# A change to a kernel

A Trainium2 kernel in raw Bass. Each change is traced through the code before it is run; then its result is given, and at the end why.

## The inputs

The reference program's inputs, by name, type and shape:

~~~text
x: float32 [8, 512, 512]
ctx_1024: float32 [8, 512, 512]
mask_BxSxS2_fk0: float32 [8, 512, 512]
L0_xattn_weights: float32 [512, 512]
L0_xattn_bias: float32 [512]
L0_ffn_weight_q: int8 [512, 512]
L0_ffn_weight_scale: float32 [512]
L0_ffn_bias: float32 [512]
~~~

## The kernel

This version passes the check below. Parts that the changes do not touch are left out, as marked.

~~~python
from contextlib import ExitStack
import concourse.bass as bass
from concourse import mybir
F32 = mybir.dt.float32
F32R = mybir.dt.float32r
BF16 = mybir.dt.bfloat16
I8 = mybir.dt.int8
I32 = mybir.dt.int32
ALU = mybir.AluOpType
ACT = mybir.ActivationFunctionType
AX_X = mybir.AxisListType.X
P = 128
D = 512
NT = D // P
BLOCK = 32
QUADS = P // BLOCK
# ... lines 17 to 19 left out
PER_BATCH = ROWS // P
# ... lines 21 to 25 left out
BODY = 2 * PER_BATCH
PHASE = PER_BATCH
HEAD = -PER_BATCH
LOOP_FIRST = PER_BATCH
# ... lines 30 to 36 stand in the diff
HALF = D // 2
def exists(base, n):
    return not isinstance(base, int) or 0 <= base + n < TILES
def last_batch(base):
    return isinstance(base, int) and base == TAIL
def slot(n, ring):
    return (PHASE + n) % ring
def wait_count(eng, sem, base, n):
    if isinstance(base, int):
        if base + n > 0:
            eng.wait_ge(sem, base + n)
# ... lines 48 to 57 stand in the diff
    with eng.Fori(0, LOOPS) as pair:
        base = eng.snap(pair * BODY + LOOP_FIRST)
# ... lines 60 to 63 left out
def xattn_ffn_kernel(nc, x, ctx_rows, mask, weights, attn_bias, weight_q, weight_scale, ffn_bias, out):
    x_rows = x.rearrange("b s d -> (b s) d")
    ctx_flat = ctx_rows.rearrange("b s d -> (b s) d")
    mask_rows = mask.rearrange("b q k -> (b q) k")
    out_rows = out.rearrange("b s d -> (b s) d")
    with ExitStack() as stack:
        def sb(name, shape, dt=F32):
            return stack.enter_context(nc.sbuf_tensor(name, shape, dt))
        def bank(name):
            return stack.enter_context(nc.psum_tensor(name, [P, D], F32))
        def sem(name):
            return stack.enter_context(nc.semaphore(name))
        def sems(name, n):
            return [sem(f"{name}{i}") for i in range(n)]
        identity = sb("identity", [P, P])
        identity16 = sb("identity16", [P, P], BF16)
        ones = sb("ones", [P, P])
# ... lines 81 to 89 stand in the diff
        attn_bias_wide = sb("attn_bias_wide", [P, NT, P])
        attn_bias_hi = sb("attn_bias_hi", [P, NT, P], F32R)
        attn_bias_lo = sb("attn_bias_lo", [P, NT, P], F32R)
        bias_w = sb("bias_w", [P, D])
        wq_words = sb("wq_words", [P, NT, D // 4], I32)
        wq_rows = sb("wq_rows", [P, NT, D], BF16)
        wq_t = sb("wq_t", [P, NT, D], BF16)
# ... lines 97 to 109 stand in the diff
        x1 = sb("x1", [P, 2, D])
        x1_plus = sb("x1_plus", [P, 2, D])
        x1_neg = sb("x1_neg", [P, 2, D])
        x1_round = sb("x1_round", [P, 2, D])
        x1_int = sb("x1_int", [P, 2, D], BF16)
        xq_t = sb("xq_t", [P, 2, NT, P], BF16)
        ffn_out = sb("ffn_out", [P, 2, D])
        out_tile = sb("out_tile", [P, 2, D])
        ct_hi = sb("ct_hi", [P, 2, NT, ROWS], F32R)
        ct_lo = sb("ct_lo", [P, 2, NT, ROWS], F32R)
        vw_hi = sb("vw_hi", [P, 2, PER_BATCH, D], F32R)
        vw_lo = sb("vw_lo", [P, 2, PER_BATCH, D], F32R)
        stats1 = sb("stats1", [P, 4, 6])
# ... lines 123 to 130 stand in the diff
        stats2 = sb("stats2", [P, 4, 6])
        meanvar2 = sb("meanvar2", [P, 4, 2])
# ... lines 133 to 143 left out
        ps_xt = bank("ps_xt")
# ... lines 145 to 150 left out
        first_ct_banks = [ps_ct, ps_vw, ps_pt, ps_attn]
        first_vw_banks = [ps_vw, ps_attn, ps_ut, ps_ffn]
# ... lines 153 to 159 stand in the diff
        first_ctx_loaded = sems("first_ctx_loaded", PER_BATCH)
        w_loaded = sems("w_loaded", NT)
# ... lines 162 to 164 left out
        ffn_bias_loaded = sem("ffn_bias_loaded")
        fills_done = sem("fills_done")
# ... lines 167 to 172 stand in the diff
        bias_hi_ready = sem("bias_hi_ready")
        bias_lo_ready = sem("bias_lo_ready")
        bias_w_done = sem("bias_w_done")
        bias_w_ready = sem("bias_w_ready")
        wq_rows_ready = sem("wq_rows_ready")
# ... lines 178 to 184 stand in the diff
        pt_done = sem("pt_done")
        attn_done = sem("attn_done")
        ut_done = sem("ut_done")
        ffn_done = sem("ffn_done")
        stats1_ready = sem("stats1_ready")
        meanvar1_ready = sem("meanvar1_ready")
# ... lines 191 to 198 stand in the diff
        ct_lo_ready = sem("ct_lo_ready")
        vw_hi_ready = sem("vw_hi_ready")
# ... lines 201 to 207 left out
        x_plus_ready = sem("x_plus_ready")
        x1_ready = sem("x1_ready")
# ... lines 210 to 233 left out
        def col(tile, n):
            k = slot(n, 4)
            return tile[:, k:k + 1]
        def batch_of(n):
            return slot(n, BODY) // PER_BATCH
        def is_tile(base, n, tile):
            return isinstance(base, int) and base + n == tile
        def ffn_bank(base, n):
            return ps_scores if is_tile(base, n, LAST - 1) else ps_ffn
        def half_of(h):
            return slice(h * HALF, (h + 1) * HALF)
        def flat(ap):
            return ap.rearrange("p t d -> p (t d)")
        block = stack.enter_context(nc.Block())
        @block.sync
# ... lines 249 to 259 stand in the diff
            for t in range(PER_BATCH):
                sp.dma_start(ctx_in[:, t, :], ctx_flat[t * P:(t + 1) * P, :]).then_inc(first_ctx_loaded[t], 16)
            for t in range(NT):
# ... lines 263 to 270 stand in the diff
                sp.dma_start(attn_bias_col[:, :], attn_bias.rearrange("(p t) -> p t", t=NT)) \
                    .then_inc(attn_bias_loaded, 16)
# ... lines 273 to 278 stand in the diff
                sp.dma_start(wscale_wide[:, :], weight_scale.rearrange("(a d) -> a d", a=1).to_broadcast([P, D])) \
                    .then_inc(wscale_loaded, 16)
# ... lines 281 to 295 stand in the diff
                    load_mask(row + n * P, slot(n, 4))
                if is_tile(base, d, 0):
                    load_ffn_constants()
                n = d - 4
                if is_tile(base, n, LAST):
                    for h in range(2):
                        sp.wait_ge(last_out_ready, h + 2)
                        sp.dma_start(out_rows[LAST * P:TILES * P, half_of(h)], last_out[:, half_of(h)]) \
                            .then_inc(last_stored, 16)
                elif exists(base, n):
                    if is_tile(base, n, LAST - 1):
                        sp.wait_ge(last_out_ready, 1)
                    else:
                        wait_count(sp, out_ready, base, n + 1)
# ... lines 310 to 314 left out
            with sp.Fori(0, LOOPS) as pair:
                base = sp.snap(pair * BODY + LOOP_FIRST)
                row = sp.snap(pair * (BODY * P) + LOOP_FIRST * P)
# ... lines 318 to 321 left out
            sp.wait_ge(out_stored[0], 16 * (TILES // 2))
            sp.wait_ge(out_stored[1], 16 * (TILES // 2 - 1))
            sp.wait_ge(last_stored, 2 * 16)
        @block.tensor
        def _(pe):
# ... lines 327 to 329 left out
            def transpose4(bank_, src, done, eye=identity):
                for t in range(NT):
                    last = nc.tensor.transpose(bank_[:, t * P:(t + 1) * P], src[:, t * P:(t + 1) * P], eye[:, :])
                last.then_inc(done, 1)
            def product3(bank_, lhs_hi, lhs_lo, rhs_hi, rhs_lo, done, before=None):
                for t in range(NT):
# ... lines 336 to 339 left out
                    last = nc.tensor.matmul(bank_, lhs_lo(t), rhs_hi(t), start=False, stop=(t == NT - 1))
                last.then_inc(done, 1)
            def first_scores():
                for h in range(2):
# ... lines 344 to 354 left out
                    pe.wait_ge(xt_lo_ready, 1)
                    done = pass_(xt_lo, ct_hi, last=True)
                done.then_inc(scores_done, 1)
            def ctx_times_w(base, n, bank_):
                j = slot(n, PER_BATCH)
                half = batch_of(n)
                product3(bank_[:, :], lambda t: ct_hi[:, half, t, j * P:(j + 1) * P],
                         lambda t: ct_lo[:, half, t, j * P:(j + 1) * P],
                         lambda t: w_hi[:, t, :], lambda t: w_lo[:, t, :], vw_done,
                         before=(lambda t: pe.wait_ge(w_lo_ready, t + 1)) if is_tile(base, n, 0) else None)
# ... lines 365 to 369 left out
            def turn_ffn_weights():
                pe.wait_ge(identity16_ready, 1)
                pe.wait_ge(wq_rows_ready, 1)
                for i in range(NT):
                    into = (ps_ut, ps_ffn)[i // 2][:, :].bitcast(BF16)
                    for o in range(NT):
                        at = (i % 2) * D + o * P
                        last = nc.tensor.transpose(into[:, at:at + P], wq_rows[:, o, i * P:(i + 1) * P],
                                                   identity16[:, :])
                    if i % 2:
                        last.then_inc(wq_t_done, 1)
            pe.wait_ge(ones_ready, 1)
            warm_up(ps_ffn, WARM_UPS)
            pe.wait_ge(identity_ready, 1)
# ... lines 384 to 390 stand in the diff
                                               ctx_in[:, t, :].rearrange("p (c t) -> p t c", t=NT)[:, i, :],
                                               identity[:, :])
                last.then_inc(first_ct_done, 1)
            def step(base, d):
                if is_tile(base, d, 0):
# ... lines 396 to 398 left out
                elif exists(base, d):
                    k = slot(d, 2)
                    half = batch_of(d)
                    wait_count(pe, xt_lo_ready, base, d + 1)
                    if slot(d, PER_BATCH) == 0:
                        wait_count(pe, ct_lo_ready, base, d + PER_BATCH)
# ... lines 405 to 415 stand in the diff
                    else:
                        wait_count(pe, x1_int_ready, base, n + 1)
                    wait_count(pe, xq_t_ready, base, n)
                    if is_tile(base, n, 0):
                        pe.wait_ge(wq_t_ready, 2)
                    transpose4(ps_ut[:, :].bitcast(BF16), x1_int[:, slot(n, 2), :], ut_done, identity16)
                def attend(n):
# ... lines 423 to 427 left out
                    wait_count(pe, x1_ready, base, n)
                    if is_tile(base, n, 0):
                        pe.wait_ge(bias_w_ready, 1)
# ... lines 431 to 439 left out
                def feed_forward(n):
                    wait_count(pe, xq_t_ready, base, n + 1)
                    if is_tile(base, n, LAST):
                        for h in range(2):
                            for t in range(NT):
                                last = nc.tensor.matmul(last_ffn_banks[h][:, 0:HALF], xq_t[:, slot(n, 2), t, :],
# ... lines 446 to 450 left out
                    for t in range(NT):
                        last = nc.tensor.matmul(ffn_bank(base, n)[:, :], xq_t[:, slot(n, 2), t, :], wq_t[:, t, :],
# ... lines 453 to 484 left out
                if exists(base, d + 4):
                    n = d + 4
                    wait_count(pe, ct_lo_ready, base, n + 1)
                    wait_count(pe, vw_lo_ready, base, n if not is_tile(base, n, PER_BATCH) else d + 1)
                    ctx_times_w(base, n, ps_vw)
                if is_tile(base, d, 1):
# ... lines 491 to 493 left out
        def _(act):
            def split_ctx(n, whole):
# ... lines 496 to 525 stand in the diff
                    wait_count(act, ffn_done, base, n - 1)
                    nc.scalar.activation(flat(xq_t[:, slot(n, 2), :, :]), ps_ut[:, :].bitcast(BF16)[:, 0:D],
                                         ACT.Copy).then_inc(xq_t_ready, 1)
                def round_integers(n):
                    wait_count(act, neg_gain_ready, base, n + 1)
                    nc.scalar.activation(x1_round[:, slot(n, 2), :], x1_neg[:, slot(n, 2), :], ACT.Identity,
                                         bias=round_magic[:, 0:1], scale=col(neg_gain, n)).then_inc(x1_round_ready, 1)
                    wait_count(act, x1_round_ready, base, n + 1)
# ... lines 534 to 548 stand in the diff
                if exists(base, d - 2) and not late:
                    clear_integers(d - 2)
                if exists(base, d + 2):
                    normalise(base, d + 2)
                if is_tile(base, d, 0):
# ... lines 554 to 556 left out
                    nc.scalar.activation(attn_bias_hi[:, :, :], attn_bias_wide[:, :, :],
                                         ACT.Copy).then_inc(bias_hi_ready, 1)
                if exists(base, d):
                    wait_count(act, pt_done, base, d + 1)
                    nc.scalar.activation(flat(pt_hi[:, slot(d, 2), :, :]), ps_pt[:, :],
                                         ACT.Copy).then_inc(pt_hi_ready, 1)
                if late:
                    clear_integers(d - 2)
                if is_tile(base, d, 0):
# ... lines 566 to 568 left out
                    nc.scalar.activation(bias_w[:, :], ps_attn[:, :], ACT.Copy).then_inc(bias_w_ready, 1)
                if exists(base, d - 1) and not is_tile(base, d - 1, LAST):
                    n = d - 1
                    wait_count(act, meanvar2_ready, base, n + 1)
                    nc.scalar.activation(x1_neg[:, slot(n, 2), :], x1[:, slot(n, 2), :], ACT.Identity,
                                         bias=meanvar2[:, slot(n, 4), 0:1], scale=-1.0).then_inc(x1_neg_ready, 1)
# ... lines 575 to 578 left out
                if is_tile(base, d, 1):
                    for i in range(2):
                        act.wait_ge(wq_t_done, i + 1)
                        nc.scalar.activation(flat(wq_t[:, 2 * i:2 * i + 2, :]), (ps_ut, ps_ffn)[i][:, :].bitcast(BF16),
                                             ACT.Copy).then_inc(wq_t_ready, 1)
            run_steps(act, step)
        @block.vector
# ... lines 586 to 605 stand in the diff
                lo_part(vw_lo[:, batch_of(n), j, :], bank_[:, :], vw_hi[:, batch_of(n), j, :], vw_lo_ready)
            def x_statistics(base, n):
                wait_dma(dve, x_loaded, base, n)
                nc.vector.bn_stats(stats1[:, slot(n, 4), :], x_in[:, slot(n, 8), :]).then_inc(stats1_ready, 1)
# ... lines 610 to 620 stand in the diff
                lo_part(w_lo[:, i, :], w_raw[:, i, :], w_hi[:, i, :], w_lo_ready)
            for t in range(1, 3):
                x_statistics(HEAD, PER_BATCH + t)
                x_mean_var(PER_BATCH + t)
            def step(base, d):
                def scale_ffn(n):
# ... lines 627 to 631 left out
                    nc.vector.scalar_tensor_tensor(out=ffn_out[:, slot(n, 2), :], in0=ffn_bank(base, n)[:, :],
                                                   scalar=col(x_scale, n), in1=wscale_wide[:, :], op0=ALU.mult,
                                                   op1=ALU.mult).then_inc(ffn_out_ready, 1)
# ... lines 635 to 638 left out
                def quantisation(n):
# ... lines 640 to 644 left out
                    nc.vector.tensor_scalar(col(q_range, n), col(abs_max, n), col(rstd2, n), QUANT_EPS,
                                            ALU.mult, ALU.max).then_inc(q_range_ready, 1)
                    wait_count(dve, q_range_ready, base, n + 1)
                    nc.vector.reciprocal(col(inv_range, n), col(q_range, n)).then_inc(inv_range_ready, 1)
                    nc.vector.tensor_scalar(col(x_scale, n), col(q_range, n), 1.0 / QMAX, None,
                                            ALU.mult).then_inc(x_scale_ready, 1)
                    wait_count(dve, inv_range_ready, base, n + 1)
                    nc.vector.tensor_scalar(col(neg_gain, n), col(inv_range, n), col(rstd2, n), -QMAX,
                                            ALU.mult, ALU.mult).then_inc(neg_gain_ready, 1)
                def residual_last():
                    n = LAST - TAIL
                    dve.wait_ge(x_plus_ready, TILES)
                    dve.wait_ge(inv_sum_ready, TILES)
                    dve.wait_ge(x1_plus_ready, TILES - 2)
# ... lines 659 to 665 stand in the diff
                                           x1[:, slot(n, 2), half_of(h)]).then_inc(last_stats2_ready, 1)
# ... lines 667 to 670 left out
                    nc.vector.tensor_scalar(x1_neg[:, slot(n, 2), :], x1[:, slot(n, 2), :],
                                            meanvar2[:, slot(n, 4), 0:1], -1.0,
                                            ALU.subtract, ALU.mult).then_inc(x1_neg_ready, 1)
                def round_last():
                    n = LAST - TAIL
                    dve.wait_ge(neg_gain_ready, TILES)
                    nc.vector.tensor_scalar(x1_round[:, slot(n, 2), :], x1_neg[:, slot(n, 2), :], col(neg_gain, n),
                                            ROUND_MAGIC, ALU.mult, ALU.add).then_inc(last_x1_round_ready, 1)
# ... lines 679 to 682 left out
                def add_up_last_but_one():
# ... lines 684 to 687 left out
                    nc.vector.tensor_tensor(out_tile[:, k, :], ffn_out[:, k, :], x1_plus[:, k, :],
                                            ALU.add).then_inc(last_out_ready, 1)
                def finish_last():
                    n = LAST - TAIL
                    dve.wait_ge(x1_plus_ready, TILES)
                    for h in range(2):
                        dve.wait_ge(last_ffn_done, h + 1)
                        nc.vector.scalar_tensor_tensor(out=last_out[:, half_of(h)], in0=last_ffn_banks[h][:, 0:HALF],
                                                       scalar=col(x_scale, n), in1=wscale_wide[:, half_of(h)],
                                                       op0=ALU.mult, op1=ALU.mult).then_inc(last_ffn_out_ready, 1)
# ... lines 698 to 709 stand in the diff
                    round_last()
# ... lines 711 to 715 left out
                if exists(base, d):
                    wait_count(dve, exp_ready, base, d + 1)
                    wait_dma(dve, mask_loaded, base, d)
                    nc.vector.tensor_tensor(probs[:, slot(d, 2), :], ps_scores[:, :], mask_in[:, slot(d, 4), :],
                                            ALU.mult).then_inc(probs_ready, 1)
                if exists(base, d + 3):
# ... lines 722 to 729 stand in the diff
                    dve.wait_ge(ones_ready, 1)
                    dve.wait_ge(attn_bias_loaded, 16)
                    for t in range(NT):
                        nc.vector.tensor_scalar(attn_bias_wide[:, t, :], ones[:, :], attn_bias_col[:, t:t + 1], None,
                                                ALU.mult).then_inc(bias_wide_ready, 1)
                    dve.wait_ge(bias_hi_ready, 1)
                    lo_part(attn_bias_lo[:, :, :], attn_bias_wide[:, :, :], attn_bias_hi[:, :, :], bias_lo_ready)
                if last_batch(base) and d > 0 and exists(base, d):
                    scale_ffn(d - 3)
                if is_tile(base, d - 1, LAST):
                    residual_last()
                elif exists(base, d - 1):
                    n = d - 1
                    wait_count(dve, attn_done, base, n + 1)
                    wait_count(dve, x_plus_ready, base, n + 1)
# ... lines 745 to 751 stand in the diff
                    wait_count(dve, x1_ready, base, n + 1)
                    nc.vector.bn_stats(stats2[:, slot(n, 4), :], x1[:, slot(n, 2), :]).then_inc(stats2_ready, 1)
                    wait_count(dve, stats2_ready, base, n + 1)
                if exists(base, d - 2) and not last_batch(base):
                    scale_ffn(d - 2)
                if exists(base, d - 1) and not is_tile(base, d - 1, LAST):
# ... lines 758 to 772 left out
        def _(pool):
            nc.gpsimd.memset(ones[:, :], 1.0).then_inc(ones_ready, 1)
            nc.gpsimd.memset(identity[:, :], 0.0).then_inc(fills_done, 1)
            nc.gpsimd.memset(minus_half[:, :], -0.5).then_inc(fills_done, 1)
# ... lines 777 to 782 stand in the diff
            nc.gpsimd.affine_select(out=identity[:, :], in_=identity[:, :], compare_op=ALU.not_equal, fill=1.0,
# ... lines 784 to 789 stand in the diff
                nc.gpsimd.tensor_tensor(scaled1[:, k, :], meanvar1[:, k, :], scale1[:, :],
                                        ALU.mult).then_inc(scaled1_ready, 1)
                wait_count(pool, scaled1_ready, base, n + 1)
# ... lines 793 to 803 stand in the diff
            nc.gpsimd.tensor_copy(flat(wq_rows[:, :, :]), flat(wq_words[:, :, :]).bitcast(I8)) \
                .then_inc(wq_rows_ready, 1)
            def step(base, d):
                def add_up(n):
                    wait_count(pool, ffn_out_ready, base, n + 1)
                    wait_count(pool, x1_plus_ready, base, n + 1)
                    if not isinstance(base, int) or base + n >= 2:
# ... lines 811 to 827 stand in the diff
                    wait_count(pool, ct_hi_ready, base, n + 1)
# ... lines 829 to 834 stand in the diff
                    nc.gpsimd.tensor_tensor(col(var_eps2, n), meanvar2[:, slot(n, 4), 1:2], eps2[:, :],
                                            ALU.add).then_inc(var_eps2_ready, 1)
                    wait_count(pool, var_eps2_ready, base, n + 1)
                    nc.gpsimd.tensor_tensor(col(rstd2, n), col(var_eps2, n), minus_half[:, :],
                                            ALU.pow).then_inc(rstd2_ready, 1)
                    if is_tile(base, n, 0):
                        pool.wait_ge(ffn_bias_loaded, 16)
                    into = x1_plus[:, slot(n, 2), :]
                    if is_tile(base, n, LAST):
                        into = last_x1_plus
                        pool.wait_ge(last_x1_ready, 2)
                    else:
                        wait_count(pool, x1_ready, base, n + 1)
                    nc.gpsimd.tensor_tensor(into, x1[:, slot(n, 2), :], ffn_bias_wide[:, :],
                                            ALU.add).then_inc(x1_plus_ready, 1)
# ... lines 850 to 876 left out
~~~

## The check

Each version is built for the chip and then run in the instruction-level simulator with its race detector on. The run must end, and the outputs must be finite and agree with the reference within bounds. A version can fail by a data race, a semaphore race, a deadlock, NaN or inf, wrong values, a read of memory that it has not written, or a refusal by the build. The simulator fills memory that was never written with NaN and refuses most reads of bytes that still belong to an earlier tile.

## Change 1, to the kernel above

~~~diff
--- before.py
+++ after.py
@@ -30,7 +30,7 @@
 LOOPS = (TILES - 2 * PER_BATCH) // BODY
 TAIL = LOOP_FIRST + LOOPS * BODY
 TAIL_STEPS = PER_BATCH + 2
-FILLS = 7
+FILLS = 8
 WARM_UPS = 7
 LAST_WARM_UPS = 5
 LAST = TILES - 1
@@ -48,10 +48,13 @@
     else:
         assert LOOP_FIRST + n > 0
         eng.wait_ge(sem, base + n)
-def wait_dma(eng, sems, base, n, dmas=1, skipped=0):
+def wait_dma(eng, sems, base, n):
     ring = len(sems)
-    uses = (PHASE + n) // ring + 1 - skipped
-    eng.wait_ge(sems[slot(n, ring)], base * (16 * dmas // ring) + (16 * uses - PHASE * (16 // ring)) * dmas)
+    uses = (PHASE + n) // ring + 1
+    eng.wait_ge(sems[slot(n, ring)], base * (16 // ring) + (16 * uses - PHASE * (16 // ring)))
+def wait_pair(eng, sems, base, n, skipped=0):
+    uses = (PHASE + n) // 4 + 1 - skipped
+    eng.wait_ge(sems[slot(n, 4) // 2], base * (4 * QUADS) + (16 * uses - 4 * PHASE) * QUADS)
 def run_steps(eng, step, tail_steps=TAIL_STEPS):
     for d in range(PER_BATCH, BODY):
         step(HEAD, d)
@@ -81,9 +84,10 @@
         minus_half = sb("minus_half", [P, 1])
         round_magic = sb("round_magic", [P, 1])
         scale1 = sb("scale1", [P, 2])
+        same_lane = sb("same_lane", [P, P])
+        own_block = sb("own_block", [P, QUADS, 2])
         eps1 = sb("eps1", [P, 1])
         eps2 = sb("eps2", [P, 1])
-        w_raw = sb("w_raw", [P, NT, D])
         w_hi = sb("w_hi", [P, NT, D], F32R)
         w_lo = sb("w_lo", [P, NT, D], F32R)
         attn_bias_col = sb("attn_bias_col", [P, NT])
@@ -97,13 +101,15 @@
         wscale_wide = sb("wscale_wide", [P, D])
         ffn_bias_wide = sb("ffn_bias_wide", [P, D])
         x_in = sb("x_in", [P, 8, D])
+        x_blocks = sb("x_blocks", [P, 4, D])
+        w_raw = x_blocks
         ctx_in = sb("ctx_in", [P, 4, D])
+        xt_raw = sb("xt_raw", [P, 2, NT, P])
         ct_raw = sb("ct_raw", [P, 2, NT, P])
         mask_in = sb("mask_in", [P, 4, D])
         x_norm = sb("x_norm", [P, 2, D])
         xt_hi = sb("xt_hi", [P, 2, NT, P], F32R)
         xt_lo = sb("xt_lo", [P, 2, NT, P], F32R)
-        x_plus = sb("x_plus", [P, 2, D])
         probs = sb("probs", [P, 2, D])
         pt_hi = sb("pt_hi", [P, 2, NT, P], F32R)
         pt_lo = sb("pt_lo", [P, 2, NT, P], F32R)
@@ -123,8 +129,9 @@
         meanvar1 = sb("meanvar1", [P, 4, 2])
         scaled1 = sb("scaled1", [P, 4, 2])
         var_eps1 = sb("var_eps1", [P, 4])
-        rstd1 = sb("rstd1", [P, 4])
-        shift1 = sb("shift1", [P, 4])
+        norm1 = sb("norm1", [P, 4, 2])
+        norm1_masked = sb("norm1_masked", [P, 2, QUADS, 2])
+        norm1_spread = sb("norm1_spread", [P, 2, QUADS, 2])
         neg_max = sb("neg_max", [P, 4])
         prob_sum = sb("prob_sum", [P, 4])
         inv_sum = sb("inv_sum", [P, 4])
@@ -153,7 +160,8 @@
         last_attn_banks = [ps_attn, ps_vw]
         last_ffn_banks = [ps_ct, ps_xt]
         x_loaded = sems("x_loaded", 8)
-        ctx_loaded = sems("ctx_loaded", 4)
+        x_blocks_loaded = sems("x_blocks_loaded", 2)
+        ctx_loaded = sems("ctx_loaded", 2)
         mask_loaded = sems("mask_loaded", 4)
         out_stored = sems("out_stored", 2)
         last_stored = sem("last_stored")
@@ -167,6 +175,8 @@
         ones_ready = sem("ones_ready")
         identity_ready = sem("identity_ready")
         identity16_ready = sem("identity16_ready")
+        own_block_ready = sem("own_block_ready")
+        same_lane_ready = sem("same_lane_ready")
         w_hi_ready = sem("w_hi_ready")
         w_lo_ready = sem("w_lo_ready")
         bias_wide_ready = sem("bias_wide_ready")
@@ -178,7 +188,8 @@
         wq_t_done = sem("wq_t_done")
         wq_t_ready = sem("wq_t_ready")
         scores_done = sem("scores_done")
-        xt_done = sem("xt_done")
+        first_xt_done = sem("first_xt_done")
+        spread_done = sem("spread_done")
         first_ct_done = sem("first_ct_done")
         ct_raw_ready = sem("ct_raw_ready")
         vw_done = sem("vw_done")
@@ -191,8 +202,11 @@
         scaled1_ready = sem("scaled1_ready")
         var_eps1_ready = sem("var_eps1_ready")
         rstd1_ready = sem("rstd1_ready")
-        shift1_ready = sem("shift1_ready")
+        norm1_ready = sem("norm1_ready")
+        norm1_masked_ready = sem("norm1_masked_ready")
+        norm1_spread_ready = sem("norm1_spread_ready")
         x_norm_ready = sem("x_norm_ready")
+        xt_raw_ready = sem("xt_raw_ready")
         xt_hi_ready = sem("xt_hi_ready")
         xt_lo_ready = sem("xt_lo_ready")
         ct_hi_ready = sem("ct_hi_ready")
@@ -249,11 +263,12 @@
         def _(sp):
             def load_x(tile, k):
                 sp.dma_start(x_in[:, k, :], x_rows[bass.ds(tile, P), :]).then_inc(x_loaded[k], 16)
-            def load_ctx(tile, k):
-                rows = ctx_flat[bass.ds(tile, P), :].rearrange("(a i) d -> i a d", a=QUADS)
+            def load_blocks(into, src, row, n, tiles, loaded):
+                k = slot(n, 4)
+                rows = src[bass.ds(row, tiles * P), :].rearrange("(a i) d -> i a d", i=BLOCK)
                 for b in range(QUADS):
-                    sp.dma_start(ctx_in[b * BLOCK:(b + 1) * BLOCK, k, :].rearrange("i (a c) -> i a c", a=QUADS),
-                                 rows[:, :, b * P:(b + 1) * P]).then_inc(ctx_loaded[k], 16)
+                    sp.dma_start(into[b * BLOCK:(b + 1) * BLOCK, k:k + tiles, :].rearrange("i t (a c) -> i (t a) c", a=QUADS),
+                                 rows[:, :, b * P:(b + 1) * P]).then_inc(loaded[k // 2], 16)
             def load_mask(tile, k):
                 sp.dma_start(mask_in[:, k, :], mask_rows[bass.ds(tile, P), :]).then_inc(mask_loaded[k], 16)
             load_x(0, 0)
@@ -263,8 +278,8 @@
                 sp.dma_start(w_raw[:, t, :], weights.rearrange("(p t) e -> p t e", t=NT)[:, t, :]) \
                     .then_inc(w_loaded[t], 16)
             load_x(1 * P, 1)
-            sp.wait_ge(first_ct_done, 1)
-            load_ctx(PER_BATCH * P, 0)
+            sp.wait_ge(first_ct_done, 2)
+            load_blocks(ctx_in, ctx_flat, PER_BATCH * P, PER_BATCH, 2, ctx_loaded)
             load_mask(0, 0)
             load_x(2 * P, 2)
             with nc.allow_non_contiguous_dma(reason="512 bias values, one per partition and chunk"):
@@ -273,6 +288,9 @@
             sp.dma_start(wq_words[:, :, :], weight_q.rearrange("(t p) i -> p t i", p=P)).then_inc(wq_loaded, 16)
             load_x(3 * P, 3)
             load_mask(1 * P, 1)
+            sp.wait_ge(w_lo_ready, NT)
+            load_blocks(x_blocks, x_rows, 1 * P, 1, 1, x_blocks_loaded)
+            load_blocks(x_blocks, x_rows, 2 * P, 2, 2, x_blocks_loaded)
             def load_ffn_constants():
                 sp.dma_start(ffn_bias_wide[:, :], ffn_bias.rearrange("(a d) -> a d", a=1).to_broadcast([P, D])) \
                     .then_inc(ffn_bias_loaded, 16)
@@ -281,15 +299,17 @@
             def step(base, d, row):
                 n = d + 4
                 if exists(base, n):
-                    wait_count(sp, x_norm_ready, base, n - 8 + 1)
-                    wait_count(sp, x_plus_ready, base, n - 8 + 1)
+                    wait_count(sp, x1_ready, base, n - 8 + 1)
                     load_x(row + n * P, slot(n, 8))
-                if exists(base, n) and not is_tile(base, n, PER_BATCH):
-                    if is_tile(base, d, 1) or is_tile(base, d, 2) or is_tile(base, d, 3):
-                        sp.wait_ge(first_ct_done, base + n - 4 + 1)
+                if n % 2 == 0 and exists(base, n):
+                    wait_count(sp, x_norm_ready, base, n - 4 + 2)
+                    load_blocks(x_blocks, x_rows, row + n * P, n, 2, x_blocks_loaded)
+                    if is_tile(base, n, PER_BATCH + 2):
+                        sp.wait_ge(first_ct_done, PER_BATCH)
                     else:
-                        wait_count(sp, ct_raw_ready, base, n - 4 + 1 - PER_BATCH)
-                    load_ctx(row + n * P, slot(n, 4))
+                        wait_count(sp, ct_raw_ready, base, n - 4 + 2 - PER_BATCH)
+                    if not is_tile(base, n, PER_BATCH):
+                        load_blocks(ctx_in, ctx_flat, row + n * P, n, 2, ctx_loaded)
                 n = d + 2
                 if exists(base, n):
                     wait_count(sp, probs_ready, base, n - 4 + 1)
@@ -384,7 +404,11 @@
             for t in range(PER_BATCH):
                 if t == PER_BATCH - 1:
                     pe.wait_ge(x_norm_ready, 1)
-                    transpose4(ps_xt, x_norm[:, 0, :], xt_done)
+                    for i in range(NT):
+                        last = nc.tensor.transpose(ps_xt[:, i * P:(i + 1) * P],
+                                                   x_norm[:, 0, :].rearrange("p (c t) -> p t c", t=NT)[:, i, :],
+                                                   identity[:, :])
+                    last.then_inc(first_xt_done, 1)
                 pe.wait_ge(first_ctx_loaded[t], 16)
                 for i in range(NT):
                     last = nc.tensor.transpose(first_ct_banks[t][:, i * P:(i + 1) * P],
@@ -405,11 +429,18 @@
                     wait_count(pe, probs_ready, base, d)
                     product3(ps_scores[:, :], lambda t: xt_hi[:, k, t, :], lambda t: xt_lo[:, k, t, :],
                              lambda t: ct_hi[:, half, t, :], lambda t: ct_lo[:, half, t, :], scores_done)
-                if exists(base, d + 1):
-                    n = d + 1
-                    wait_count(pe, x_norm_ready, base, n + 1)
-                    wait_count(pe, xt_lo_ready, base, n)
-                    transpose4(ps_xt, x_norm[:, slot(n, 2), :], xt_done)
+                def spread_norm(n):
+                    wait_count(pe, norm1_masked_ready, base, n)
+                    wait_count(pe, norm1_spread_ready, base, n - 1)
+                    nc.tensor.matmul(ps_xt[:, 0:2 * QUADS], same_lane[:, :],
+                                     norm1_masked[:, slot(n, 2), :, :].rearrange("p a c -> p (a c)"),
+                                     start=True, stop=True).then_inc(spread_done, 1)
+                if is_tile(base, d, 0):
+                    pe.wait_ge(xt_lo_ready, 1)
+                    pe.wait_ge(same_lane_ready, 2 * QUADS - 1)
+                    spread_norm(d + 1)
+                if exists(base, d + 2):
+                    spread_norm(d + 2)
                 def turn_integers(n):
                     if is_tile(base, n, LAST):
                         pe.wait_ge(last_x1_int_ready, 1)
@@ -496,30 +527,41 @@
                 j = slot(n, PER_BATCH)
                 nc.scalar.activation(ct_hi[:, batch_of(n), :, j * P:(j + 1) * P], whole,
                                      ACT.Copy).then_inc(ct_hi_ready, 1)
+            def normalise_first():
+                act.wait_ge(norm1_ready, 1)
+                nc.scalar.activation(x_norm[:, 0, :], x_in[:, 0, :], ACT.Identity, bias=norm1[:, 0, 1:2],
+                                     scale=norm1[:, 0, 0:1]).then_inc(x_norm_ready, 1)
             def normalise(base, n):
-                wait_count(act, shift1_ready, base, n + 1)
-                wait_count(act, xt_done, base, n - 1)
-                nc.scalar.activation(x_norm[:, slot(n, 2), :].rearrange("p (t c) -> p t c", t=NT),
-                                     x_in[:, slot(n, 8), :].rearrange("p (c t) -> p t c", t=NT), ACT.Identity,
-                                     bias=col(shift1, n), scale=col(rstd1, n)).then_inc(x_norm_ready, 1)
-            def split_x(base, n):
-                wait_count(act, xt_done, base, n + 1)
-                nc.scalar.activation(flat(xt_hi[:, slot(n, 2), :, :]), ps_xt[:, :], ACT.Copy).then_inc(xt_hi_ready, 1)
+                k = slot(n, 2)
+                wait_count(act, spread_done, base, n)
+                wait_count(act, x_norm_ready, base, n - 1)
+                nc.scalar.activation(norm1_spread[:, k, :, :].rearrange("p a c -> p (a c)"), ps_xt[:, 0:2 * QUADS],
+                                     ACT.Copy).then_inc(norm1_spread_ready, 1)
+                wait_count(act, norm1_spread_ready, base, n)
+                wait_pair(act, x_blocks_loaded, base, n)
+                wait_count(act, xt_raw_ready, base, n - 2)
+                for a in range(QUADS):
+                    last = nc.scalar.activation(x_norm[:, k, a * P:(a + 1) * P], x_blocks[:, slot(n, 4), a * P:(a + 1) * P],
+                                                ACT.Identity, bias=norm1_spread[:, k, a, 1:2],
+                                                scale=norm1_spread[:, k, a, 0:1])
+                last.then_inc(x_norm_ready, 1)
+            def split_x(n, whole):
+                nc.scalar.activation(flat(xt_hi[:, slot(n, 2), :, :]), whole, ACT.Copy).then_inc(xt_hi_ready, 1)
             def split_vw(base, n, bank_):
                 wait_count(act, vw_done, base, n + 1)
                 nc.scalar.activation(vw_hi[:, batch_of(n), slot(n, PER_BATCH), :], bank_[:, :],
                                      ACT.Copy).then_inc(vw_hi_ready, 1)
             for t in range(PER_BATCH):
                 if t == 1:
-                    normalise(HEAD, PER_BATCH)
+                    normalise_first()
                 if t == PER_BATCH // 2:
-                    split_x(HEAD, PER_BATCH)
+                    act.wait_ge(first_xt_done, 1)
+                    split_x(PER_BATCH, ps_xt[:, :])
                 act.wait_ge(first_ct_done, t + 1)
                 split_ctx(PER_BATCH + t, first_ct_banks[t][:, :].rearrange("p (t k) -> p t k", t=NT))
             for t in range(NT):
                 act.wait_ge(w_loaded[t], 16)
                 nc.scalar.activation(w_hi[:, t, :], w_raw[:, t, :], ACT.Copy).then_inc(w_hi_ready, 1)
-            normalise(HEAD, PER_BATCH + 1)
             def step(base, d):
                 def clear_integers(n):
                     wait_count(act, ut_done, base, n + 1)
@@ -534,15 +576,18 @@
                     wait_count(act, ut_done, base, n - 1)
                     nc.scalar.activation(x1_int[:, slot(n, 2), :], x1_round[:, slot(n, 2), :], ACT.Copy,
                                          bias=-ROUND_MAGIC).then_inc(x1_int_ready, 1)
+                if exists(base, d + 4):
+                    wait_count(act, ct_raw_ready, base, d + 4 + 1 - PER_BATCH)
+                    split_ctx(d + 4, ct_raw[:, slot(d + 4, 2), :, :])
                 if exists(base, d):
                     wait_count(act, neg_max_ready, base, d + 1)
                     nc.scalar.activation(ps_scores[:, :], ps_scores[:, :], ACT.Exp, bias=col(neg_max, d),
                                          scale=1.0, accum_out=col(prob_sum, d)).then_inc(exp_ready, 1)
+                if is_tile(base, d, 0):
+                    normalise(base, d + 1)
                 if exists(base, d + 1):
-                    split_x(base, d + 1)
-                if exists(base, d + 4):
-                    wait_count(act, ct_raw_ready, base, d + 4 + 1 - PER_BATCH)
-                    split_ctx(d + 4, ct_raw[:, slot(d + 4, 2), :, :])
+                    wait_count(act, xt_raw_ready, base, d + 1)
+                    split_x(d + 1, flat(xt_raw[:, slot(d + 1, 2), :, :]))
                 if last_batch(base) and d > 0 and not is_tile(base, d - 2, LAST):
                     round_integers(d - 2)
                 late = last_batch(base) and exists(base, d)
@@ -586,20 +631,25 @@
         def _(dve):
             def lo_part(lo, whole, hi, ready):
                 nc.vector.tensor_tensor(lo, whole, hi.bitcast(F32), ALU.subtract).then_inc(ready, 1)
-            def split_x(base, n):
+            def split_x(base, n, whole):
                 wait_count(dve, xt_hi_ready, base, n + 1)
-                lo_part(flat(xt_lo[:, slot(n, 2), :, :]), ps_xt[:, :], flat(xt_hi[:, slot(n, 2), :, :]), xt_lo_ready)
+                lo_part(flat(xt_lo[:, slot(n, 2), :, :]), whole, flat(xt_hi[:, slot(n, 2), :, :]), xt_lo_ready)
+            def turn_x(base, n):
+                wait_count(dve, x_norm_ready, base, n + 1)
+                wait_count(dve, xt_lo_ready, base, n - 1)
+                turn_blocks(xt_raw[:, slot(n, 2), :, :], x_norm[:, slot(n, 2), :], xt_raw_ready)
+            def turn_blocks(into, blocks, ready):
+                nc.vector.transpose(into.rearrange("p t (a i) -> p t a i", a=QUADS),
+                                    blocks.rearrange("p (a j t) -> p t a j", a=QUADS, t=NT)).then_inc(ready, 1)
             def split_first_ctx(t):
                 dve.wait_ge(ct_hi_ready, t + 1)
                 lo_part(ct_lo[:, batch_of(PER_BATCH + t), :, t * P:(t + 1) * P],
                         first_ct_banks[t][:, :].rearrange("p (t k) -> p t k", t=NT),
                         ct_hi[:, batch_of(PER_BATCH + t), :, t * P:(t + 1) * P], ct_lo_ready)
             def turn_ctx(base, n):
-                wait_dma(dve, ctx_loaded, base, n, dmas=QUADS, skipped=1)
+                wait_pair(dve, ctx_loaded, base, n, skipped=1)
                 wait_count(dve, ct_lo_ready, base, n - 1)
-                nc.vector.transpose(ct_raw[:, slot(n, 2), :, :].rearrange("p t (a i) -> p t a i", a=QUADS),
-                                    ctx_in[:, slot(n, 4), :].rearrange("p (a j t) -> p t a j", a=QUADS, t=NT)) \
-                    .then_inc(ct_raw_ready, 1)
+                turn_blocks(ct_raw[:, slot(n, 2), :, :], ctx_in[:, slot(n, 4), :], ct_raw_ready)
             def split_vw(base, n, bank_):
                 j = slot(n, PER_BATCH)
                 wait_count(dve, vw_hi_ready, base, n + 1)
@@ -610,11 +660,15 @@
                 wait_count(dve, stats1_ready, base, n + 1)
             def x_mean_var(n):
                 nc.vector.bn_aggr(meanvar1[:, slot(n, 4), :], stats1[:, slot(n, 4), :]).then_inc(meanvar1_ready, 1)
+            nc.vector.memset(own_block[:, :, :], 0.0).then_inc(own_block_ready, 1)
+            dve.wait_ge(own_block_ready, 1)
+            for a in range(QUADS):
+                nc.vector.memset(own_block[a * BLOCK:(a + 1) * BLOCK, a, :], 1.0).then_inc(own_block_ready, 1)
             x_statistics(HEAD, PER_BATCH)
             x_mean_var(PER_BATCH)
             for t in range(PER_BATCH):
                 if t == PER_BATCH // 2:
-                    split_x(HEAD, PER_BATCH)
+                    split_x(HEAD, PER_BATCH, ps_xt[:, :])
                 split_first_ctx(t)
             for i in range(NT):
                 dve.wait_ge(w_hi_ready, i + 1)
@@ -659,7 +713,7 @@
                     for h in range(2):
                         dve.wait_ge(last_attn_done, h + 1)
                         nc.vector.scalar_tensor_tensor(out=x1[:, slot(n, 2), half_of(h)], in0=last_attn_banks[h][:, 0:HALF],
-                                                       scalar=col(inv_sum, n), in1=x_plus[:, slot(n, 2), half_of(h)],
+                                                       scalar=col(inv_sum, n), in1=x_in[:, slot(n, 8), half_of(h)],
                                                        op0=ALU.mult, op1=ALU.add).then_inc(last_x1_ready, 1)
                         dve.wait_ge(last_x1_ready, h + 1)
                         nc.vector.bn_stats(last_stats2[:, h, :],
@@ -698,12 +752,14 @@
                         dve.wait_ge(last_ffn_out_ready, h + 1)
                         nc.vector.tensor_tensor(last_out[:, half_of(h)], last_out[:, half_of(h)],
                                                 last_x1_plus[:, half_of(h)], ALU.add).then_inc(last_out_ready, 1)
+                if exists(base, d + 4):
+                    turn_ctx(base, d + 4)
+                if exists(base, d + 1) and not is_tile(base, d, 0):
+                    turn_x(base, d + 1)
                 if exists(base, d):
                     wait_count(dve, scores_done, base, d + 1)
                     nc.vector.tensor_reduce(col(neg_max, d), ps_scores[:, :], AX_X, ALU.max,
                                             negate=True).then_inc(neg_max_ready, 1)
-                if exists(base, d + 4):
-                    turn_ctx(base, d + 4)
                 if last_batch(base) and d > 0:
                     quantisation(d - 2)
                 if is_tile(base, d - 2, LAST):
@@ -722,8 +778,10 @@
                     x_mean_var(d + 3)
                 if exists(base, d):
                     nc.vector.reciprocal(col(inv_sum, d), col(prob_sum, d)).then_inc(inv_sum_ready, 1)
+                if is_tile(base, d, 0):
+                    turn_x(base, d + 1)
                 if exists(base, d + 1):
-                    split_x(base, d + 1)
+                    split_x(base, d + 1, flat(xt_raw[:, slot(d + 1, 2), :, :]))
                 if is_tile(base, d, 0):
                     for t in range(2):
                         split_vw(base, d + t, first_vw_banks[t])
@@ -745,7 +803,7 @@
                     wait_count(dve, inv_sum_ready, base, n + 1)
                     wait_count(dve, x1_plus_ready, base, n - 1)
                     nc.vector.scalar_tensor_tensor(out=x1[:, slot(n, 2), :], in0=ps_attn[:, :], scalar=col(inv_sum, n),
-                                                   in1=x_plus[:, slot(n, 2), :], op0=ALU.mult,
+                                                   in1=x_in[:, slot(n, 8), :], op0=ALU.mult,
                                                    op1=ALU.add).then_inc(x1_ready, 1)
                     if is_tile(base, d, LAST):
                         split_probs(d)
@@ -777,6 +835,7 @@
             nc.gpsimd.memset(round_magic[:, :], ROUND_MAGIC).then_inc(fills_done, 1)
             nc.gpsimd.memset(scale1[:, 0:1], -1.0).then_inc(fills_done, 1)
             nc.gpsimd.memset(scale1[:, 1:2], SCORE_DIV ** 2).then_inc(fills_done, 1)
+            nc.gpsimd.memset(same_lane[:, :], 0.0).then_inc(fills_done, 1)
             nc.gpsimd.memset(eps1[:, :], LN_EPS * SCORE_DIV ** 2).then_inc(fills_done, 1)
             nc.gpsimd.memset(eps2[:, :], LN_EPS).then_inc(fills_done, 1)
             pool.wait_ge(fills_done, FILLS)
@@ -784,6 +843,12 @@
                                     base=0, pattern=[[-1, P]], channel_multiplier=1).then_inc(identity_ready, 1)
             pool.wait_ge(identity_ready, 1)
             nc.gpsimd.tensor_copy(identity16[:, :], identity[:, :]).then_inc(identity16_ready, 1)
+            for a in range(1 - QUADS, QUADS):
+                nc.gpsimd.affine_select(out=same_lane[:, :], in_=same_lane[:, :], compare_op=ALU.not_equal, fill=1.0,
+                                        base=a * BLOCK, pattern=[[-1, P]],
+                                        channel_multiplier=1).then_inc(same_lane_ready, 1)
+                pool.wait_ge(same_lane_ready, a + QUADS)
+            pool.wait_ge(own_block_ready, 1 + QUADS)
             def norm_factors(base, n):
                 k = slot(n, 4)
                 wait_count(pool, meanvar1_ready, base, n + 1)
@@ -793,11 +858,18 @@
                 nc.gpsimd.tensor_tensor(col(var_eps1, n), scaled1[:, k, 1:2], eps1[:, :],
                                         ALU.add).then_inc(var_eps1_ready, 1)
                 wait_count(pool, var_eps1_ready, base, n + 1)
-                nc.gpsimd.tensor_tensor(col(rstd1, n), col(var_eps1, n), minus_half[:, :],
+                nc.gpsimd.tensor_tensor(norm1[:, k, 0:1], col(var_eps1, n), minus_half[:, :],
                                         ALU.pow).then_inc(rstd1_ready, 1)
                 wait_count(pool, rstd1_ready, base, n + 1)
-                nc.gpsimd.tensor_tensor(col(shift1, n), scaled1[:, k, 0:1], col(rstd1, n),
-                                        ALU.mult).then_inc(shift1_ready, 1)
+                nc.gpsimd.tensor_tensor(norm1[:, k, 1:2], scaled1[:, k, 0:1], norm1[:, k, 0:1],
+                                        ALU.mult).then_inc(norm1_ready, 1)
+                if is_tile(base, n, 0):
+                    return
+                wait_count(pool, norm1_ready, base, n + 1)
+                wait_count(pool, spread_done, base, n - 2)
+                nc.gpsimd.tensor_tensor(norm1_masked[:, slot(n, 2), :, :],
+                                        norm1[:, k, :].rearrange("p (a c) -> p a c", a=1).to_broadcast([P, QUADS, 2]),
+                                        own_block[:, :, :], ALU.mult).then_inc(norm1_masked_ready, 1)
             for t in range(3):
                 norm_factors(HEAD, PER_BATCH + t)
             pool.wait_ge(wq_loaded, 16)
@@ -811,17 +883,6 @@
                         wait_dma(pool, out_stored, base, n - 2)
                     nc.gpsimd.tensor_tensor(out_tile[:, slot(n, 2), :], ffn_out[:, slot(n, 2), :],
                                             x1_plus[:, slot(n, 2), :], ALU.add).then_inc(out_ready, 1)
-                if exists(base, d + 3):
-                    norm_factors(base, d + 3)
-                if exists(base, d):
-                    wait_dma(pool, x_loaded, base, d)
-                    if is_tile(base, d, 0):
-                        pool.wait_ge(bias_w_ready, 1)
-                    wait_count(pool, x1_ready, base, d - 1)
-                    nc.gpsimd.tensor_tensor(x_plus[:, slot(d, 2), :], x_in[:, slot(d, 8), :], bias_w[:, :],
-                                            ALU.add).then_inc(x_plus_ready, 1)
-                if last_batch(base) and d > 0 and exists(base, d):
-                    add_up(d - 3)
                 if exists(base, d + 4):
                     n = d + 4
                     j = slot(n, PER_BATCH)
@@ -829,6 +890,18 @@
                     nc.gpsimd.tensor_tensor(ct_lo[:, batch_of(n), :, j * P:(j + 1) * P], ct_raw[:, slot(n, 2), :, :],
                                             ct_hi[:, batch_of(n), :, j * P:(j + 1) * P].bitcast(F32),
                                             ALU.subtract).then_inc(ct_lo_ready, 1)
+                if exists(base, d + 3):
+                    norm_factors(base, d + 3)
+                if exists(base, d):
+                    wait_dma(pool, x_loaded, base, d)
+                    if is_tile(base, d, 0):
+                        pool.wait_ge(bias_w_ready, 1)
+                        pool.wait_ge(x_norm_ready, 1)
+                    wait_count(pool, stats1_ready, base, d + 1)
+                    nc.gpsimd.tensor_tensor(x_in[:, slot(d, 8), :], x_in[:, slot(d, 8), :], bias_w[:, :],
+                                            ALU.add).then_inc(x_plus_ready, 1)
+                if last_batch(base) and d > 0 and exists(base, d):
+                    add_up(d - 3)
                 if exists(base, d - 1):
                     n = d - 1
                     wait_count(pool, meanvar2_ready, base, n + 1)
~~~

### Trace

1. The hunks in order.
   - FILLS goes from 7 to 8. `wait_dma` loses `dmas`; `wait_pair` is new.
   - New SBUF: `same_lane`, `own_block`, `x_blocks` (with `w_raw` as its alias), `xt_raw`, `norm1`, `norm1_masked`, `norm1_spread`. Removed: `x_plus`, `rstd1`, `shift1`.
   - `ctx_loaded` shrinks to 2 semaphores; `x_blocks_loaded` has 2; ready and done semaphores are added.
   - SP: `load_blocks` moves one or two tiles, and waits change. PE: tile 0 is still transposed in `ps_xt`; later tiles get `spread_norm`.
   - ACT: `normalise` reads blocks, and `split_ctx` moves before exp. DVE: `turn_x`, own_block memsets, `turn_ctx` moved first, x1 reads `x_in`.
   - Pool: `same_lane` built, `norm_factors` masks, the bias is added in place into `x_in`, and ct_lo moves first.

2. Fill counts. The memsets are identity, minus_half, round_magic, two for scale1, same_lane, eps1, eps2: 8 = FILLS. `range(1 - QUADS, QUADS)` gives a = -3..3, with self-waits `a + QUADS` = 1..7, and PE waits `2 * QUADS - 1` = 7. DVE increments `own_block_ready` 1 + 4 times and Pool waits for 5. The partition slices start at 0/32/64/96.

3. Semaphore values of the pairs. PER_BATCH is 4 (four first banks). Tile 1: base -4, n 5, uses 3, value -64 + 32*4 = 64. Its single-tile load is 4 DMAs, 64 on sem 0. Tiles 2 and 3 give 64 on sem 1. Tile 4: n 8, uses 4, 128. Middle, base 12, n 0: uses 2, 192 + 64 = 256; tile 12 is the fourth use of sem 0. Context tile 4 with skipped=1: 64. Can a later load fill an earlier wait? The (4,5) load follows `x_norm_ready` 2, which comes after tile 1's wait. The context load (8,9) waits for ct_raw_ready 2, tiles 4 and 5 turned. Closed.

4. Does the merged layout match? Partition 32b+i, column 128a+c of `x_blocks` holds row 32a+i, feature 128b+c. `(t a)` merges because the tile stride 512 is 4*128. DVE turns 32x32 blocks, so output partition 32b+j, chunk t, column 32a+i holds feature 4(32b+j)+t. That equals the `(c t)` mapping in the first PE transposes.

5. Scale values. The masked operand keeps `norm1[p]` only in column a = p//32. `same_lane` sums partitions congruent mod 32, so output [32b+i, a] = norm1[32a+i], the row needed. The output is 8 fp32 columns, within one bank, with start=True.

6. `ps_xt` reuse. Tile 1's spread waits for `xt_lo_ready` 1, after both readers of the first transpose. Spread n waits `norm1_spread_ready` n-1, whose increment follows ACT's read of spread n-1. The last tile's FFN also uses `ps_xt`; PE passed `xt_lo_ready` for LAST in its scores, and that descends from the last spread read.

7. Small rings. Mask n waits spread_done n-2; `norm1_spread` n waits `x_norm_ready` n-1, meaning tile n-2 is normalised; `x_norm` n waits xt_raw_ready n-2, tile n-2 turned. For tile 2 that last wait is empty, yet slot 0 was read by PE. ACT waits spread_done 2, issued after those transposes, and MATMULs complete in program order. `xt_raw` n waits `xt_lo_ready` n-1, tile n-2's second reader.

8. Only the last of four activations increments `x_norm_ready`. The Trainium skill states that ScalarE's queue is strict FIFO; it does not spell out completion order there as it does for TensorE. This is a residual risk, though a FIFO pipeline of equal-sized operations gives no printed path to reordering.

9. `x_blocks` reuse. w_raw is read by ACT and then by DVE for w_lo; SP waits `w_lo_ready` NT before loading slot 1. Slot 0 is loaded later still. Pair n waits `x_norm_ready` n-2, so tiles n-4 and n-3 are normalised.

10. `x_in` in place. Pool waits for stats1_ready of the tile, and at tile 0 also `x_norm_ready` 1 for the ACT reader. x1 waits `x_plus_ready`, or TILES in `residual_last`. SP reloads after x1_ready n-7, tile n-8. The removed wait on x1_ready d-1 protected only the 2-slot `x_plus`. `norm1[:, 0]` is rewritten for tile 4 after the same tile-0 wait.

11. `split_ctx(d + 4)` now precedes exp(d). At d = 4 it writes tile 8's columns in the half that scores of tiles 0..3 read. ACT already ran exp(3), after neg_max and scores_done 4, so those reads have ended. Pool's ct_lo inherits that through `ct_hi_ready`.

12. Deadlock at step 0. PE scores, DVE turn_ctx(4) and neg_max, ACT split_ctx(4), exp(0), normalise(1) (spread 1, x_blocks 64), DVE probs, inv_sum, turn_x(1), ACT split_x(1), normalise(2). PE's spread 2 waits for norm1_spread 1, after exp(0), whose scores were issued earlier. SP's x_norm_ready 2 is met by normalise(1). No cycle.

13. Step 2 is tighter: DVE starts with turn_ctx(6), loaded by SP in step 2. SP needs x_norm_ready 4 (ACT step 1) and first_ct_done 4. Neither needs DVE step 2. In a loop step d, SP needs normalise(d+1) from ACT step d-1 and x1 of tile d-4. In the tail no loads remain; turn_x(d+1) needs ACT step d-1, and quantisation(d-2) follows it without needing it. `wait_count` assertions hold: SP's smallest is 4 + 4 - 7 = 1.

14. Space. Printed buffers after the change: constants 1848; w_hi/lo 16384; bias column and three copies 6160; bias_w 2048; wq 10240; wide constants 4096; x_in 16384; x_blocks 8192; ctx_in 8192; raw pair 8192; mask 8192; x_norm 4096; xt pair 8192; probs 4096; pt 8192; x1 group 16384; x1_int and xq_t 4096; outputs 8192; ct 32768; vw 32768; small statistics 512. The sum is 209224, against about 208 KiB. Left-out columns take about 160, leaving a little over 3,000. The change adds 672. Two separate 2048-byte last-tile buffers would not fit now. Their declarations are left out; `into = last_x1_plus` without a slice reads like a view rather than a tensor. The total cannot be completed.

15. The four engines' orders, counts, layout and values all close. The riskiest new access is the ACT write of `x_norm` and `norm1_spread` over 2-slot rings, closed by `wait_count(act, xt_raw_ready, base, n - 2)` and `wait_count(act, x_norm_ready, base, n - 1)`. Unseen space is the main doubt. The forecast is a pass.

Verdict before the run: it passes the check (chance of passing: 75 in 100).

### Result

The version passed the check.

## Why change 1 passed

A near version failed with a data race:

~~~text
RaceCondition: Single-core race (core 0)
WRITE(norm1_masked) without proper synchronization with prior op READ(norm1_masked) which is PE instruction #76, but this WRITE is only synchronized with PE instructions through #27.
Prior Instruction I-495 :  PE Matmult wait:S[same_lane_ready]>=7 out=[dt.float32@ps_xt_set:[[512, 128], [1, 8]]] in=[dt.float32@norm1_masked_set+8:[[16, 128], [1, 8]], dt.float32@same_lane_set:[[128, 128], [1, 128]]] start_tensor_calc=True stop_tensor_calc=True tile_size=(128, 128) tile_position=(0, 0)  update:S[spread_done]++1
[cut]
~~~

From that version to this one:

~~~diff
--- before.py
+++ after.py
@@ -439,5 +439,5 @@
                     pe.wait_ge(xt_lo_ready, 1)
                     pe.wait_ge(same_lane_ready, 2 * QUADS - 1)
-                    spread_norm(1)
+                    spread_norm(d + 1)
                 if exists(base, d + 2):
                     spread_norm(d + 2)
~~~

The easiest place to break is PE's first read of `norm1_masked`, at tile 0, where base is -4 and d is 4. `spread_norm(d + 1)` passes n = 5, so `wait_count(pe, norm1_masked_ready, base, n)` waits for -4 + 5 = 1. That is tile 1's mask, because tile 0 returns before masking.

The near version passes n = 1. Then base + n is -3 and the `if base + n > 0:` guard in `wait_count` emits no wait. The slot hides the slip: `slot(1, 2)` and `slot(5, 2)` are both 1, so the same bytes are read, the `+8` of the message. Its I-495 carries only `S[same_lane_ready]>=7`, a wait met before Pool's `norm_factors` begins.

The cut message does not name the write. It is likely Pool's tile 1 mask: its `wait_count(pool, spread_done, base, n - 2)` is empty, while tile 3's waits for `spread_done` 1 and would be ordered after that matmul.

The deciding rule comes from the code, the guard in `wait_count`; the message confirms the missing order. The Trainium skill's architecture page says engines run in parallel and synchronise only through semaphores.

The trace in hindsight. The forecast was right. One clause is false: step 13 says that in the tail no loads remain, but SP's `n = d + 2` branch still loads the masks of the last two tiles in tail steps 0 and 1. This is harmless, since each waits only for `probs_ready` of tile d - 2, from an earlier step. The recount agrees: 8 fills, `wait_pair` values 64, 128 and 256, 209224 bytes printed and 672 added.

Steps 6, 7 and 12 decide most of it, through the reuse of `ps_xt` and the two-slot rings and through the order at step 0. One gap remains: they cover overwriting of `norm1_masked`, but no step works out PE's producer wait, `norm1_masked_ready` 1, which is where the near version broke.

Step 8 left same-queue completion order on ACT open; the pass shows that the checker accepts it and settles nothing about the chip. Step 14 rested on left-out declarations, and the pass settles that the buffers fit.

To carry over. When a helper's index is relative to a base and its wait is skipped for non-positive counts, work out both the ring slot and the wait value for each call with the real base. An absolute index can hit the right slot and still drop the producer wait.
